# Second layer's attention normalisation and final affine: VectorE intermediates moved from SBUF to PSUM

A Trainium2 kernel in raw Bass, reviewed for correctness before it was run.

## The reference

~~~python
import numpy as np
import jax
import jax.numpy as jnp
def _softmax(x, axis=-1):
    return jax.nn.softmax(x, axis=axis)
def _gelu(x):
    return jax.nn.gelu(x, approximate=True)
def _silu(x):
    return jax.nn.silu(x)
def _sigmoid(x):
    return jax.nn.sigmoid(x)
def _layernorm(x, axis=-1, eps=1e-05):
    m = jnp.mean(x, axis=axis, keepdims=True)
    v = jnp.var(x, axis=axis, keepdims=True)
    return (x - m) / jnp.sqrt(v + eps)
def _scatter_add(tgt, idx, src, axis=0):
    return tgt.at[idx].add(src)
def _segment_sum(src, seg, n):
    return jax.ops.segment_sum(src, seg, n)
kernel_name = 'mk_gnn_preln_d2_gnn_r8_095f28'
def setup_inputs(seed: int=0):
    np.random.seed(seed)
    _w = jnp.asarray
    def _rec_inputs():
        import jax
        import jax.numpy as jnp
        _gk = jax.random.key(seed)
        x = -0.0002117 + 1 * jax.random.normal(jax.random.fold_in(_gk, 1), (6250, 512), jnp.float32)
        src = jax.random.randint(jax.random.fold_in(_gk, 2), (100000,), 0, 6250, jnp.int32)
        dst = jax.random.randint(jax.random.fold_in(_gk, 3), (100000,), 0, 6250, jnp.int32)
        _o = jnp.argsort(dst, stable=True)
        src = src[_o]
        dst = dst[_o]
        return (x, src, dst)
    x, src, dst = _rec_inputs()
    def _L0_gnn_setup():
        import jax, jax.numpy as jnp
        import numpy as np
        N_NODES = 6250
        N_EDGES = 100000
        D_IN = 512
        D_OUT = 512
        EPS = 1e-05
        key = jax.random.key(seed)
        k1, k2, k3, k4, k5 = jax.random.split(key, 5)
        x = jax.random.normal(k1, (N_NODES, D_IN), dtype=jnp.float32)
        edge_index = jax.random.randint(k2, (2, N_EDGES), 0, N_NODES, dtype=jnp.int64)
        s = 1.0 / np.sqrt(D_IN)
        W_l = jax.random.uniform(k3, (D_OUT, D_IN), jnp.float32, -s, s)
        b_l = jnp.zeros((D_OUT,), jnp.float32)
        W_r = jax.random.uniform(k4, (D_OUT, D_IN), jnp.float32, -s, s)
        gamma = jnp.ones((D_OUT,), jnp.float32)
        beta = jnp.zeros((D_OUT,), jnp.float32)
        return {'x': x, 'edge_index': edge_index, 'W_l': W_l, 'b_l': b_l, 'W_r': W_r, 'gamma': gamma, 'beta': beta}
    _L0_gnn_all = _L0_gnn_setup()
    _L0_gnn_in = {k: v for k, v in _L0_gnn_all.items() if k in ('W_l', 'b_l', 'W_r', 'gamma', 'beta')}
    del _L0_gnn_all
    def _L1_gnn_setup():
        import jax, jax.numpy as jnp
        import numpy as np
        N_NODES = 5000
        N_EDGES = 80000
        DIM_H = 512
        N_HEADS = 8
        D_HEAD = DIM_H // N_HEADS
        def _exphormer_attn(x, edge_index, Wq, Wk, Wv):
            N, D = x.shape
            H, d = (N_HEADS, D_HEAD)
            Q = (x @ Wq).reshape(N, H, d)
            K = (x @ Wk).reshape(N, H, d)
            V = (x @ Wv).reshape(N, H, d)
            src, dst = (edge_index[0], edge_index[1])
            scale = np.float32(1.0 / np.sqrt(d))
            score = jnp.einsum('ehd,ehd->eh', K[src], Q[dst]) * scale
            score = jnp.exp(jnp.clip(score, -5.0, 5.0))[..., None]
            msg = V[src] * score
            wV = jax.ops.segment_sum(msg, dst, num_segments=N)
            Z = jax.ops.segment_sum(score, dst, num_segments=N)
            return (wV / (Z + 1e-06)).reshape(N, D)
        key = jax.random.key(seed)
        ks = jax.random.split(key, 8)
        x = jax.random.normal(ks[0], (N_NODES, DIM_H), dtype=jnp.float32)
        edge_index = jax.random.randint(ks[1], (2, N_EDGES), 0, N_NODES, dtype=jnp.int32)
        virt_h = jax.random.normal(ks[2], (1, DIM_H), dtype=jnp.float32)
        virt_edge_index = jnp.zeros((2, 1), dtype=jnp.int32)
        s = 1.0 / np.sqrt(DIM_H)
        Wq = jax.random.normal(ks[3], (DIM_H, DIM_H), dtype=jnp.float32) * s
        Wk = jax.random.normal(ks[4], (DIM_H, DIM_H), dtype=jnp.float32) * s
        Wv = jax.random.normal(ks[5], (DIM_H, DIM_H), dtype=jnp.float32) * s
        bn_gamma = jnp.ones((DIM_H,), dtype=jnp.float32)
        bn_beta = jnp.zeros((DIM_H,), dtype=jnp.float32)
        return {'x': x, 'edge_index': edge_index, 'virt_h': virt_h, 'virt_edge_index': virt_edge_index, 'Wq': Wq, 'Wk': Wk, 'Wv': Wv, 'bn_gamma': bn_gamma, 'bn_beta': bn_beta}
    _L1_gnn_all = _L1_gnn_setup()
    _L1_gnn_in = {k: v for k, v in _L1_gnn_all.items() if k in ('virt_h', 'virt_edge_index', 'Wq', 'Wk', 'Wv', 'bn_gamma', 'bn_beta')}
    del _L1_gnn_all
    return {'x': x, 'src': src, 'dst': dst, 'L0_gnn_W_l': _L0_gnn_in['W_l'], 'L0_gnn_b_l': _L0_gnn_in['b_l'], 'L0_gnn_W_r': _L0_gnn_in['W_r'], 'L0_gnn_gamma': _L0_gnn_in['gamma'], 'L0_gnn_beta': _L0_gnn_in['beta'], 'L1_gnn_virt_h': _L1_gnn_in['virt_h'], 'L1_gnn_virt_edge_index': _L1_gnn_in['virt_edge_index'], 'L1_gnn_Wq': _L1_gnn_in['Wq'], 'L1_gnn_Wk': _L1_gnn_in['Wk'], 'L1_gnn_Wv': _L1_gnn_in['Wv'], 'L1_gnn_bn_gamma': _L1_gnn_in['bn_gamma'], 'L1_gnn_bn_beta': _L1_gnn_in['bn_beta']}
def reference(x, src, dst, L0_gnn_W_l, L0_gnn_b_l, L0_gnn_W_r, L0_gnn_gamma, L0_gnn_beta, L1_gnn_virt_h, L1_gnn_virt_edge_index, L1_gnn_Wq, L1_gnn_Wk, L1_gnn_Wv, L1_gnn_bn_gamma, L1_gnn_bn_beta):
    import jax
    import jax.numpy as jnp
    def _L0_gnn_ref(x, edge_index, W_l, b_l, W_r, gamma, beta):
        import jax, jax.numpy as jnp
        import numpy as np
        N_NODES = 6250
        N_EDGES = 100000
        D_IN = 512
        D_OUT = 512
        EPS = 1e-05
        N = x.shape[0]
        src = edge_index[0]
        dst = edge_index[1]
        agg = jax.ops.segment_sum(x[src], dst, num_segments=N)
        deg = jax.ops.segment_sum(jnp.ones_like(dst, jnp.float32), dst, num_segments=N)
        mean_nb = agg / jnp.maximum(deg, 1.0)[:, None]
        h = mean_nb @ W_l.T + b_l + x @ W_r.T
        h = jax.nn.relu(h)
        mu = jnp.mean(h, axis=0)
        var = jnp.mean((h - mu) ** 2, axis=0)
        out = (h - mu) * jax.lax.rsqrt(var + EPS) * gamma + beta
        return out
    def _L1_gnn_ref(x, edge_index, virt_h, virt_edge_index, Wq, Wk, Wv, bn_gamma, bn_beta):
        import jax, jax.numpy as jnp
        import numpy as np
        N_NODES = 5000
        N_EDGES = 80000
        DIM_H = 512
        N_HEADS = 8
        D_HEAD = DIM_H // N_HEADS
        def _exphormer_attn(x, edge_index, Wq, Wk, Wv):
            N, D = x.shape
            H, d = (N_HEADS, D_HEAD)
            Q = (x @ Wq).reshape(N, H, d)
            K = (x @ Wk).reshape(N, H, d)
            V = (x @ Wv).reshape(N, H, d)
            src, dst = (edge_index[0], edge_index[1])
            scale = np.float32(1.0 / np.sqrt(d))
            score = jnp.einsum('ehd,ehd->eh', K[src], Q[dst]) * scale
            score = jnp.exp(jnp.clip(score, -5.0, 5.0))[..., None]
            msg = V[src] * score
            wV = jax.ops.segment_sum(msg, dst, num_segments=N)
            Z = jax.ops.segment_sum(score, dst, num_segments=N)
            return (wV / (Z + 1e-06)).reshape(N, D)
        h_attn = _exphormer_attn(x, edge_index, Wq, Wk, Wv)
        h = x + h_attn
        mean = jnp.mean(h, axis=0)
        var = jnp.mean(jnp.square(h - mean), axis=0)
        return (h - mean) * jax.lax.rsqrt(var + 1e-05) * bn_gamma + bn_beta
    edge_index = jnp.stack([src, dst])
    h = jnp.maximum(_layernorm(x, axis=-1), 0.0)
    x = x + _L0_gnn_ref(h, edge_index, L0_gnn_W_l, L0_gnn_b_l, L0_gnn_W_r, L0_gnn_gamma, L0_gnn_beta)
    h = jnp.maximum(_layernorm(x, axis=-1), 0.0)
    x = x + _L1_gnn_ref(h, edge_index, L1_gnn_virt_h, L1_gnn_virt_edge_index, L1_gnn_Wq, L1_gnn_Wk, L1_gnn_Wv, L1_gnn_bn_gamma, L1_gnn_bn_beta)
    return x
_drawn_inputs = setup_inputs
def setup_inputs(seed=0):
    import zlib
    import numpy as np
    out = dict(_drawn_inputs(seed))
    spreads = {'L0_gnn_b_l': (0.0, 0.1),
     'L0_gnn_gamma': (1.0, 0.2),
     'L0_gnn_beta': (0.0, 0.1),
     'L1_gnn_bn_gamma': (1.0, 0.2),
     'L1_gnn_bn_beta': (0.0, 0.1)}
    factors = {}
    for name, (base, spread) in spreads.items():
        noise = np.random.default_rng([zlib.crc32(name.encode()), seed]).standard_normal(out[name].shape)
        drawn = base * np.exp(spread * noise) if base else spread * noise
        out[name] = jnp.asarray(drawn.astype(out[name].dtype))
    for name, factor in factors.items():
        out[name] = (out[name] * factor).astype(out[name].dtype)
    return out
~~~

## The kernel before

This version passed the check below.

Parts that the change does not touch are left out, as marked.

~~~python
from contextlib import ExitStack
import concourse.bass as bass
from concourse import mybir
F32 = mybir.dt.float32
F32R = mybir.dt.float32r
I32 = mybir.dt.int32
I16 = mybir.dt.int16
F16 = mybir.dt.float16
ALU = mybir.AluOpType
ACT = mybir.ActivationFunctionType
AX = mybir.AxisListType.X
ds = bass.ds
P = 128
EPS = 1e-5
HEADS = 8
def build(nc, x, src, dst, W_l, b_l, W_r, gamma0, beta0, Wq, Wk, Wv, gamma1, beta1, out):
    N, D = x.shape
    E = src.shape[0]
    DH = D // HEADS
    KC = D // P
    WINDOWS = -(-N // P)
    LAST = N - (WINDOWS - 1) * P
    WIDTH = D + HEADS
    G = 2
    GE = G * P
    GROUPS = -(-E // GE)
    U = 8
    H = 2
    ITERS = -(-(GROUPS + WINDOWS - 1) // U)
    STEPS = ITERS * U
    TCH = -(-(STEPS + U) // P)
    TS = TCH * P
    TAIL = (GROUPS + 1) * GE - E
    OUTSIDE = 1 << 14
    PAIRS = WINDOWS // 2
    NB = 4
    FOURS = WINDOWS // NB
    assert WINDOWS * WIDTH < 1 << 15 and N <= OUTSIDE and WINDOWS == 2 * PAIRS + 1 == NB * FOURS + 1 and TS <= 512 and GROUPS <= 512 and D == 512
    src_pad = nc.dram_tensor("src_pad", (GROUPS + 1, GE), I32).ap()
    dst_pad = nc.dram_tensor("dst_pad", (GROUPS + 1, GE), I32).ap()
    y_d = nc.dram_tensor("y_d", (WINDOWS * P, 2 * D), F16).ap()
    h1_d = nc.dram_tensor("h1_d", (WINDOWS * P, D), F32).ap()
    x1_d = nc.dram_tensor("x1_d", (WINDOWS * P, D), F32).ap()
    kv_d = nc.dram_tensor("kv_d", (WINDOWS * P, 2 * D), F32).ap()
    def sb(ctx, name, shape, dt=F32):
        return ctx.enter_context(nc.sbuf_tensor(name, shape, dt))
    def pb(ctx, name, shape):
        return ctx.enter_context(nc.psum_tensor(name, shape, F32))
    life = ExitStack()
    def sem(name):
        return life.enter_context(nc.semaphore(name))
    def sems(name, n):
        return [sem(f"{name}{k}") for k in range(n)]
    with life:
# ... lines 55 to 67 left out
        def alone(eng):
            eng.sem_inc(alone_count, 1)
        def window(w, width=D):
            return sums[:, ds(w * WIDTH, width)]
        def nc_block():
# ... lines 73 to 76 left out
        def prepare():
            with ExitStack() as ctx:
# ... lines 79 to 108 left out
                def _(block):
# ... lines 110 to 123 left out
                    def _(pool):
                        nc.gpsimd.memset(fill[:, 0, :], 0).then_inc(filled, 1)
                        nc.gpsimd.memset(fill[:, 1, :], WINDOWS * P).then_inc(filled, 1)
                        nc.gpsimd.memset(ident[:, :], 0.0).then_inc(made, 1)
                        nc.gpsimd.memset(ones[:, :], 1.0).then_inc(const, 1)
                        exact = dict(allow_small_or_imprecise_dtypes=True)
# ... lines 130 to 132 left out
                        nc.gpsimd.iota(lane[:, :], pattern=[[1, P]], base=0, channel_multiplier=0, **exact).then_inc(const, 1)
                        pool.wait_ge(made, 1)
                        nc.gpsimd.affine_select(out=ident[:, :], in_=ident[:, :], compare_op=ALU.not_equal, fill=1.0,
                                                base=0, pattern=[[-1, P]], channel_multiplier=1).then_inc(const, 1)
# ... lines 137 to 168 left out
                    def _(dve):
                        done = [0]
                        def then(ins):
                            done[0] += 1
                            ins.then_inc(chain, 1)
                            dve.wait_ge(chain, done[0])
                        dve.wait_ge(const, 6)
                        dve.wait_ge(got_first, 16)
# ... lines 177 to 207 left out
        def dense(A_bc, C_bc):
            M = 3
            given = (Wq, Wk, Wv)
            with ExitStack() as ctx:
# ... lines 212 to 244 left out
                def _(block):
                    @block.sync
                    def _(sp):
# ... lines 248 to 251 left out
                        def keep(w, par):
                            sp.wait_ge(h_made, w + 1)
                            sp.dma_start(x1_d[ds(w * P, P), :], x1[:, par, :]).then_inc(kept[par], 16)
                            sp.dma_start(h1_d[ds(w * P, P), :], h[:, par, :]).then_inc(kept[par], 16)
                        def store(w, par):
# ... lines 257 to 284 left out
                    def _(pool):
                        def shift(w, i, par):
                            pool.wait_ge(x_in[par], 16 * (i + 1))
                            nc.gpsimd.tensor_tensor(x_sb[:, par, :], x_sb[:, par, :], C_bc[:, :], ALU.add).then_inc(t_sum, 1)
                        with pool.Fori(0, PAIRS) as i:
                            for par in range(2):
# ... lines 291 to 293 left out
                    def _(dve):
# ... lines 295 to 300 left out
                        dve.wait_ge(grown, 1)
                        nc.vector.tensor_scalar(grow[:, 0, :], norm2, -1.0, float(199 << 23), ALU.mult, ALU.add).then_inc(grown, 1)
                        nc.vector.tensor_scalar(grow[:, 1, :], norm2, float(52 << 23), None, ALU.add).then_inc(grown, 1)
                        dve.wait_ge(grown, 3)
                        for k in range(2):
                            dve.wait_ge(w_in[k], 16)
                            nc.vector.tensor_tensor(w_st[k][:, :, :], w_st[k][:, :, :],
                                                    grow[:, k, :].bitcast(F32).unsqueeze(1).to_broadcast([P, KC, D]),
                                                    ALU.mult).then_inc(w_grown, 1)
                        for k in range(M):
                            for c in range(KC):
                                part_low(k * KC + c, w_st[k % 2][:, c, :], w_lo[:, k, c, :], w_hi[:, k, c, :], w_high, w_split)
                        def statistics(w, i, par):
# ... lines 314 to 325 left out
                            then(nc.vector.bn_aggr(mv[:, :], st[:, :]), 4)
                            nc.vector.tensor_scalar(sd[:, :], mv[:, 1:2], EPS, None, ALU.add).then_inc(var_ready, 1)
                            dve.wait_ge(dev_ready, w + 1)
                            if later(w):
# ... lines 330 to 334 left out
                        def split_h(w, par):
                            if later(w):
                                dve.wait_ge(made, M * (w - 1))
                            part_low(w, ps_t[par][:, :], hT_lo[:, par, :], hT_hi[:, par, :], high, split)
                        def read(w, i, par):
                            dve.wait_ge(made, M * w + 2)
                            if later(w):
                                dve.wait_ge(stored[par], 16 * i)
# ... lines 343 to 364 left out
                    def _(act):
                        act.wait_ge(w_in[0], 16)
                        for c in range(KC):
                            if c >= 2:
                                act.wait_ge(w_normed, c - 1)
                            nc.scalar.activation(x1[:, c % 2, :], w_st[0][:, c, :], ACT.Square).then_inc(w_squared, 1)
                        for k in range(M):
                            for c in range(KC):
# ... lines 373 to 377 left out
                        def norm(w, i, par):
# ... lines 379 to 384 left out
                            nc.scalar.activation(h[:, par, :], x1[:, par, :], ACT.Relu, bias=nb[:, par:par + 1],
                                                 scale=rs[:, par:par + 1]).then_inc(h_made, 1)
                        def high_h(w, par):
                            act.wait_ge(turned, w + 1)
                            if later(w):
                                act.wait_ge(made, M * (w - 1))
                            nc.scalar.copy(hT_hi[:, par, :], ps_t[par][:, :]).then_inc(high, 1)
                        def read(w, i, par):
                            act.wait_ge(made, M * w + M)
                            if later(w):
                                act.wait_ge(stored[par], 16 * i)
# ... lines 396 to 416 left out
                    def _(pe):
                        for c in range(KC):
                            pe.wait_ge(w_squared, c + 1)
                            nc.tensor.matmul(ps_o[1][0][:, :], ones[:, :], x1[:, c % 2, :], start=(c == 0), stop=(c == KC - 1)).then_inc(w_normed, 1)
                        def turn(w, par):
                            pe.wait_ge(h_made, w + 1)
# ... lines 423 to 427 left out
                        def products(w, par):
# ... lines 429 to 432 left out
                            for k in range(M):
                                for c in range(KC):
                                    hi, lo = (t[:, par, c * P:(c + 1) * P] for t in (hT_hi, hT_lo))
                                    for j, (a, b) in enumerate(((hi, w_hi), (hi, w_lo), (lo, w_hi))):
                                        last = nc.tensor.matmul(ps_o[par][k][:, :], a, b[:, k, c, :],
                                                                start=(c == 0 and j == 0), stop=(c == KC - 1 and j == 2))
                                last.then_inc(made, 1)
                        turn(0, 0)
                        pe.wait_ge(w_split, M * KC)
# ... lines 442 to 449 left out
        def embed(w_r16, bias, unscale):
            with ExitStack() as ctx:
# ... lines 452 to 487 left out
                def _(block):
# ... lines 489 to 520 left out
                    def _(dve):
                        done = [0]
                        def then(ins):
                            done[0] += 1
                            ins.then_inc(chain, 1)
                            dve.wait_ge(chain, done[0])
                        for k in range(2):
                            dve.wait_ge(w_in[k], 16)
# ... lines 529 to 535 left out
                        for c in range(KC):
                            nc.vector.tensor_scalar(diag[:, c, :], ident[:, :], base2[:, c:c + 1].bitcast(F32), None, ALU.mult).then_inc(spread, 1)
                        def stats(q, b, buf):
                            nc.vector.bn_stats(st[:, b, :], x_sb[:, buf, b, :]).then_inc(counted, 1)
# ... lines 540 to 542 left out
                        def variances(q, n):
                            dve.wait_ge(joined, q * NB + n)
                            nc.vector.tensor_scalar(sd[:, 0:n], mv[:, 0:n, 1], EPS, None, ALU.add).then_inc(var_ready, 1)
                        def scales(q, buf, n):
                            dve.wait_ge(dev_ready, q + 1)
                            nc.vector.reciprocal(rs[:, buf, 0:n], sd[:, 0:n]).then_inc(scale_ready, 1)
                            dve.wait_ge(scale_ready, q + 1)
                            nc.vector.scalar_tensor_tensor(nb[:, buf, 0:n], mv[:, 0:n, 0], -1.0, rs[:, buf, 0:n],
                                                           ALU.mult, ALU.mult).then_inc(shift_ready, 1)
                        def split_h(w, par):
                            dve.wait_ge(high, w + 1)
                            nc.vector.tensor_tensor(slot(w, 1), ps_t[par][:, :], slot(w, 0), ALU.subtract).then_inc(split, 1)
                        def low_y(w, par):
                            dve.wait_ge(y_high, w + 1)
                            nc.vector.scalar_tensor_tensor(y16[:, par, 1, :], ps_o[par][:, :], 2.0 ** -15, y16[:, par, 0, :],
                                                           ALU.mult, ALU.subtract).then_inc(y_low, 1)
                        dve.wait_ge(x_in[0], 16)
                        for b in range(NB):
# ... lines 561 to 593 left out
                    def _(act):
                        def deviation(q, n):
                            act.wait_ge(var_ready, q + 1)
                            nc.scalar.activation(sd[:, 0:n], sd[:, 0:n], ACT.Sqrt, scale=2.0 ** -20).then_inc(dev_ready, 1)
                        def rectify(w, q, buf, b):
                            act.wait_ge(shift_ready, q + 1)
                            if not below(w, 2):
                                act.wait_ge(turned, w - 1)
                            nc.scalar.activation(h[:, b % 2, :], x_sb[:, buf, b, :], ACT.Relu, bias=nb[:, buf, b:b + 1],
                                                 scale=rs[:, buf, b:b + 1]).then_inc(h_made, 1)
                        def high_h(w, par):
                            act.wait_ge(turned, w + 1)
                            nc.scalar.copy(slot(w, 0), ps_t[par][:, :]).then_inc(high, 1)
                        def high_y(w, par, before):
                            act.wait_ge(made, w + 1)
                            if not below(w, 2):
                                act.wait_ge(stored[par], 16 * before)
                            nc.scalar.activation(y16[:, par, 0, :], ps_o[par][:, :], ACT.Copy, scale=2.0 ** -15).then_inc(y_high, 1)
                        act.wait_ge(grown, 1)
                        for k in range(2):
# ... lines 614 to 642 left out
                    def _(pe):
# ... lines 644 to 664 left out
                        def products(w, par):
# ... lines 666 to 668 left out
                            for c in range(KC):
                                for part, of in ((0, 0), (0, 1), (1, 0)):
                                    last = nc.tensor.matmul(ps_o[par][:, :], slots[:, ds(w * 2 * WIDTH + part * D + c * P, P)], w_l16[:, of, c, :],
                                                            start=(c == 0 and part == of == 0), stop=(c == KC - 1 and part == 1))
                            last.then_inc(made, 1)
                        turn(0, 0)
                        pe.wait_ge(w_split, KC)
# ... lines 676 to 683 left out
        def aggregate(w_r16, bias, S1, S2):
            with ExitStack() as ctx:
# ... lines 686 to 700 left out
                IN_FLUSH = 8
                @nc_block()
                def _(block):
# ... lines 704 to 713 left out
                    def _(dve):
# ... lines 715 to 725 left out
                        def flush(w, at, par, n=P):
# ... lines 727 to 729 left out
                            dve.wait_ge(flushing, base + 1)
                            nc.vector.reciprocal(rd[:, :], rd[:, :]).then_inc(flushing, 1)
                            nc.vector.scalar_tensor_tensor(zb[:, :], psz[:, ds(par, D)], 2.0 ** -15, bias[:, :],
                                                           ALU.mult, ALU.add).then_inc(flushing, 1)
                            dve.wait_ge(flushing, base + 3)
                            nc.vector.scalar_tensor_tensor(pre[:, :], pss[:, ds(par, D)], rd[:, 0:1], zb[:, :],
                                                           ALU.mult, ALU.add).then_inc(flushing, 1)
                            dve.wait_ge(flushing, base + 4)
                            dve.sem_inc(flushed, 1)
                            nc.vector.tensor_scalar(to, pre[:, :], 0.0, None, ALU.max).then_inc(flushing, 1)
                            dve.wait_ge(flushing, base + 5)
                            kept = sums[0:n, ds(at, D)]
                            nc.vector.tensor_tensor(S1[0:n, :], S1[0:n, :], kept, ALU.add).then_inc(flushing, 1)
                            nc.vector.tensor_tensor(sq[0:n, :], kept, kept, ALU.mult).then_inc(flushing, 1)
                            dve.wait_ge(flushing, base + 7)
                            nc.vector.tensor_tensor(S2[0:n, :], S2[0:n, :], sq[0:n, :], ALU.add).then_inc(flushing, 1)
                        def flush_before(s):
                            [new] = load_values(mybir.EngineType.DVE, new_t, s, 1, 1)
# ... lines 748 to 812 left out
        def batch_norm(tag, before, gamma, beta, after):
            with ExitStack() as ctx:
# ... lines 815 to 821 left out
                after(A_bc, C_bc)
        def coefficients(tag, gamma, beta, S1, S2, A_bc, C_bc, unscale=None):
            with ExitStack() as ctx:
                gb = sb(ctx, "gb" + tag, [1, 2, D])
# ... lines 826 to 830 left out
                def _(block):
# ... lines 832 to 843 left out
                    def _(dve):
                        done = [0]
                        def then(ins):
                            done[0] += 1
                            ins.then_inc(chain, 1)
                            dve.wait_ge(chain, done[0])
                        dve.wait_ge(tot, 1)
                        then(nc.vector.tensor_scalar(mu[:, :], ps_s[0][:, :], 1.0 / N, None, ALU.mult))
# ... lines 852 to 854 left out
                        if unscale is not None:
                            then(nc.vector.tensor_tensor(var[:, :], var[:, :], unscale[:, :], ALU.mult))
                            then(nc.vector.tensor_tensor(var[:, :], var[:, :], unscale[:, :], ALU.mult))
                        nc.vector.tensor_scalar(var[:, :], var[:, :], 0.0, EPS, ALU.max, ALU.add).then_inc(var_ready, 1)
                        dve.wait_ge(dev_ready, 1)
                        then(nc.vector.reciprocal(var[:, :], var[:, :]))
# ... lines 861 to 870 left out
        def attend():
            HA = 5
            AHEAD = 4
            with ExitStack() as ctx:
# ... lines 875 to 887 left out
                reduced, clipped, weighed, by_act, by_dve = (
                    sem("reduced"), sem("clipped"), sem("weighed"), sem("scaled_by_act"), sem("scaled_by_dve"))
                ps_made, high = sem("ps_made1"), sem("weights_high")
                slots = sums[:, :].bitcast(F16)
                def steps(i, u, delta):
                    s = i * U + u + delta
# ... lines 894 to 897 left out
                def _(block):
# ... lines 899 to 920 left out
                    def _(act):
# ... lines 922 to 926 left out
                        def weigh(s, i, u):
# ... lines 928 to 932 left out
                            for g in range(G):
                                for h in range(HA):
                                    v = kv[:, u, g, D + h * DH:D + (h + 1) * DH]
                                    last = nc.scalar.mul(v, v, wgt[:, u, g * HEADS + h:g * HEADS + h + 1])
                            last.then_inc(by_act, 1)
                        def at(i, u):
# ... lines 939 to 944 left out
                    def _(dve):
                        dve.sem_inc(multiplied, 2)
                        def one_hot(s, i, u):
                            dve.wait_ge(ps_made, s + 1)
                            nc.vector.tensor_tensor(hot[:, u, :, :], lane[:, :].unsqueeze(1).to_broadcast([P, G, P]),
                                                    rel_t[:, ds(s * G, G)].unsqueeze(2).to_broadcast([P, G, P]),
                                                    ALU.is_equal).then_inc(hot_made, 1)
                        def multiply(s, i, u):
                            dve.wait_ge(rows_in[u], 16 * G * (i + 1))
                            dve.wait_ge(expanded, AHEAD + s + 1)
                            k = kv[:, u, :, 0:D]
                            nc.vector.tensor_tensor(k, k, ps_q[u % 2][:, :].rearrange("p (g d) -> p g d", g=G), ALU.mult).then_inc(multiplied, 1)
                        def scale(s, i, u):
                            dve.wait_ge(weighed, s + 1)
                            v = kv[:, u, :, D + HA * DH:2 * D].rearrange("p g (h d) -> p g h d", d=DH)
                            w = wgt[:, u, :].rearrange("p (g h) -> p g h", g=G)[:, :, HA:HEADS]
                            nc.vector.tensor_tensor(v, v, w.unsqueeze(3).to_broadcast([P, G, HEADS - HA, DH]), ALU.mult)
                            dve.wait_ge(high, s + 1)
                            nc.vector.tensor_tensor(parts[:, u % 4, :, 1, :], wgt[:, u, :].rearrange("p (g h) -> p g h", g=G),
                                                    parts[:, u % 4, :, 0, :].bitcast(F32), ALU.subtract).then_inc(by_dve, 1)
                        def reduce(s, i, u):
                            dve.wait_ge(multiplied, s + 3)
                            nc.vector.tensor_reduce(score[:, u, :].rearrange("p (g h) -> p g h", g=G),
                                                    kv[:, u, :, 0:D].rearrange("p g (h d) -> p g h d", h=HEADS),
                                                    AX, ALU.add).then_inc(reduced, 1)
                        def clip(s, i, u):
                            dve.wait_ge(reduced, s + 1)
                            nc.vector.tensor_scalar(score[:, u, :], score[:, u, :], -5.0, 5.0, ALU.max, ALU.min).then_inc(clipped, 1)
                        def flush(at, par):
                            nc.vector.tensor_reduce(sums[:, ds(at + D, HEADS)], psc[:, 0:2 * HEADS].rearrange("p (t h) -> p h t", t=2),
                                                    AX, ALU.add)
                            nc.vector.tensor_copy(sums[:, ds(at, D)], pss[:, ds(par, D)])
                        def flush_ended(s, i, u):
                            if not isinstance(s, int) or s:
                                [new] = load_values(mybir.EngineType.DVE, new_t, s, 1, 1)
                                with dve.If(new):
                                    [at] = load_values(mybir.EngineType.DVE, col_t, s - 1, 1, (WINDOWS - 1) * WIDTH)
                                    [par] = load_values(mybir.EngineType.DVE, par_t, s - 1, 1, D)
                                    dve.wait_ge(ps_made, s + U)
                                    alone(dve)
                                    flush(at, par)
                        def at(i, u):
                            if step := steps(i, u, 0):
                                multiply(*step)
                            if step := steps(i, u, -1):
                                scale(*step)
                            if step := steps(i, u, 0):
                                reduce(*step)
# ... lines 993 to 1001 left out
                        dve.wait_ge(ps_made, U + STEPS)
                        flush((WINDOWS - 1) * WIDTH, (WINDOWS - 1) % 2 * D)
                    @block.tensor
                    def _(pe):
# ... lines 1006 to 1008 left out
                            pe.wait_ge(hot_made, s + 1)
                            pe.wait_ge(copied, s + 1)
                            for g in range(G):
                                last = nc.tensor.transpose(ps_h[:, g * P:(g + 1) * P], hot[:, u, g, :].bitcast(F32), ident[:, :])
                            last.then_inc(turned, 1)
                        def expand(s, i, u):
                            [col] = load_values(mybir.EngineType.PE, col_t, s, 1, (WINDOWS - 1) * WIDTH)
                            pe.wait_ge(copied, s + 2)
                            pe.wait_ge(multiplied, s + 1)
                            for g in range(G):
                                for k in range(2):
                                    last = nc.tensor.matmul(ps_q[u % 2][:, g * D:(g + 1) * D], hotT[:, u % 2, g * P:(g + 1) * P],
                                                            slots[:, ds(col * 2 + k * D, D)], start=(k == 0), stop=(k == 1))
                            last.then_inc(expanded, 1)
                        def total(s, i, u):
                            [par] = load_values(mybir.EngineType.PE, par_t, s, 1, D)
                            [new] = load_values(mybir.EngineType.PE, new_t, s, 1, 1)
                            pe.wait_ge(clipped, s + 1)
                            with pe.If(new):
                                nc.tensor.matmul(pss[:, ds(par, D)], zero[0:1, 0:P], zero[0:1, :], start=True, stop=False, skip_group_check=True)
                                pe.wait_ge(clipped, s + 2)
                                nc.tensor.matmul(psc[:, 0:2 * HEADS], zero[0:1, 0:P], zero[0:1, 0:2 * HEADS],
                                                 start=True, stop=False, skip_group_check=True)
                            pe.wait_ge(by_act, s + 1)
                            pe.wait_ge(by_dve, s + 1)
                            for g in range(G):
                                nc.tensor.matmul(pss[:, ds(par, D)], hot[:, u, g, :].bitcast(F32), kv[:, u, g, D:2 * D],
                                                 start=False, stop=(g == G - 1), skip_group_check=True)
                            for g in range(G):
                                last = nc.tensor.matmul(psc[:, 0:2 * HEADS], hot[:, u, g, :], parts[:, u % 4, g, :, :].rearrange("p t h -> p (t h)"),
                                                        start=False, stop=(g == G - 1), skip_group_check=True)
                            last.then_inc(ps_made, 1)
                        def at(i, u):
                            if step := steps(i, u, -2):
                                total(*step)
                            if step := steps(i, u, 2):
                                turn(*step)
                            if step := steps(i, u, 1):
                                expand(*step)
                        times(pe, at, -2, 2)
        def attended(S1, S2):
            with ExitStack() as ctx:
                h1 = sb(ctx, "h1b", [P, NB, D])
                sq = sb(ctx, "sq1", [P, NB, D])
                ps_1 = pb(ctx, "ps_1", [P, 512])
                zero2, h_in, inverse, weighted, made, squared, summed1, summed2 = (
                    sem("zeroed_S2"), sems("h_in2", NB), sem("inverse"), sem("weighted"), sem("h_made2"), sem("squared1"),
                    sem("summed1b"), sem("summed2b"))
                @nc_block()
                def _(block):
                    @block.sync
                    def _(sp):
                        def load(w, b):
                            sp.wait_ge(made, w + 1)
                            sp.dma_start(h1[:, b, :], h1_d[ds(w * P, P), :]).then_inc(h_in[b], 16)
                        with sp.Fori(0, FOURS) as i:
                            for b in range(NB):
                                load(NB * i + b, b)
                        load(WINDOWS - 1, 0)
                    @block.gpsimd
                    def _(pool):
                        nc.gpsimd.memset(S2[:, :], 0.0).then_inc(zero2, 1)
                        pool.wait_ge(zero2, 1)
                        def add_square(w, b, n=P):
                            pool.wait_ge(squared, w + 1)
                            nc.gpsimd.tensor_tensor(S2[0:n, :], S2[0:n, :], sq[0:n, b, :], ALU.add).then_inc(summed2, 1)
                            pool.wait_ge(summed2, w + 1)
                        with pool.Fori(0, FOURS) as i:
                            for b in range(NB):
                                add_square(NB * i + b, b)
                        add_square(WINDOWS - 1, 0, LAST)
                    @block.tensor
                    def _(pe):
                        column_sums(pe, ps_1, made, NB, summed1)
                    @block.scalar
                    def _(act):
                        def square(w, b):
                            act.wait_ge(made, w + NB + 1)
                            if not isinstance(w, int) or w >= NB:
                                act.wait_ge(summed2, w - NB + 1)
                            alone(act)
                            nc.scalar.activation(sq[:, b, :], window(w), ACT.Square).then_inc(squared, 1)
                        for w in range(NB):
                            square(w, w)
                        with act.Fori(1, FOURS) as i:
                            for b in range(NB):
                                square(NB * i + b, b)
                        square(WINDOWS - 1, 0)
                    @block.vector
                    def _(dve):
                        dve.sem_inc(made, NB)
                        weights = sums[:, :].rearrange("p (w c) -> p w c", c=WIDTH)[:, :, D:WIDTH]
                        nc.vector.tensor_scalar(weights, weights, 1e-6, None, ALU.add).then_inc(inverse, 1)
                        dve.wait_ge(inverse, 1)
                        nc.vector.reciprocal(weights, weights).then_inc(inverse, 1)
                        dve.wait_ge(inverse, 2)
                        def weight(w):
                            v = window(w).rearrange("p (h d) -> p h d", h=HEADS)
                            z = sums[:, ds(w * WIDTH + D, HEADS)].unsqueeze(2).to_broadcast([P, HEADS, DH])
                            nc.vector.tensor_tensor(v, v, z, ALU.mult).then_inc(weighted, 1)
                        def add_h1(w, i, b):
                            dve.wait_ge(h_in[b], 16 * (i + 1))
                            dve.wait_ge(weighted, w + 1)
                            nc.vector.tensor_tensor(window(w), window(w), h1[:, b, :], ALU.add).then_inc(made, 1)
                        weight(0)
                        with dve.Fori(0, FOURS) as i:
                            for b in range(NB):
                                weight(NB * i + b + 1)
                                add_h1(NB * i + b, i, b)
                        add_h1(WINDOWS - 1, FOURS, 0)
                        dve.wait_ge(summed1, WINDOWS)
                        share_of(S1, ps_1)
        def finish(A_bc, C_bc):
            with ExitStack() as ctx:
                x1 = sb(ctx, "x1b", [P, NB, D])
                o = sb(ctx, "o", [P, NB, D])
                x_in, shifted, scaled, done, stored = sems("x_in3", NB), sem("shifted"), sem("scaled1"), sem("done"), sems("stored_", NB)
                @nc_block()
                def _(block):
                    @block.sync
                    def _(sp):
                        def load(w, b):
                            sp.wait_ge(done, w + 1)
                            sp.dma_start(x1[:, b, :], x1_d[ds(w * P, P), :]).then_inc(x_in[b], 16)
                        with sp.Fori(0, FOURS) as i:
                            for b in range(NB):
                                load(NB * i + b, b)
                        load(WINDOWS - 1, 0)
                    @block.scalar
                    def _(act):
                        def store(w, b, n=P):
                            act.wait_ge(done, w + NB + 1)
                            act.dma_start(out[ds(w * P, n), :], o[0:n, b, :]).then_inc(stored[b], 16)
                        with act.Fori(0, FOURS) as i:
                            for b in range(NB):
                                store(NB * i + b, b)
                        store(WINDOWS - 1, 0, LAST)
                        for b in range(NB):
                            act.wait_ge(stored[b], 16 * (FOURS + (b == 0)))
                    @block.gpsimd
                    def _(pool):
                        def shift(w, i, b):
                            pool.wait_ge(x_in[b], 16 * (i + 1))
                            nc.gpsimd.tensor_tensor(x1[:, b, :], x1[:, b, :], C_bc[:, :], ALU.add).then_inc(shifted, 1)
                        with pool.Fori(0, FOURS) as i:
                            for b in range(NB):
                                shift(NB * i + b, i, b)
                        shift(WINDOWS - 1, FOURS, 0)
                    @block.vector
                    def _(dve):
                        dve.sem_inc(done, NB)
                        def scale(w):
                            nc.vector.tensor_tensor(window(w), window(w), A_bc[:, :], ALU.mult).then_inc(scaled, 1)
                        def add(w, i, b):
                            dve.wait_ge(shifted, w + 1)
                            dve.wait_ge(scaled, w + 1)
                            if not isinstance(i, int) or i:
                                dve.wait_ge(stored[b], 16 * i)
                            nc.vector.tensor_tensor(o[:, b, :], window(w), x1[:, b, :], ALU.add).then_inc(done, 1)
                        scale(0)
                        for w in range(NB):
                            scale(w + 1)
                            add(w, 0, w)
                        with dve.Fori(1, FOURS) as i:
                            for b in range(NB):
                                scale(NB * i + b + 1)
                                add(NB * i + b, i, b)
                        add(WINDOWS - 1, FOURS, 0)
        with early, ExitStack() as layer:
            prepare()
            A_bc = sb(layer, "A_bc0", [P, D])
            C_bc = sb(layer, "C_bc0", [P, D])
            with ExitStack() as front:
                w_r16 = sb(front, "w_r16", [P, 2, KC, D], F16)
                bias = sb(front, "bias", [P, D])
                unscale = sb(front, "unscale", [P, D])
                embed(w_r16, bias, unscale)
                S1 = sb(front, "S10", [P, D])
                S2 = sb(front, "S20", [P, D])
                aggregate(w_r16, bias, S1, S2)
                coefficients("0", gamma0, beta0, S1, S2, A_bc, C_bc, unscale)
            dense(A_bc, C_bc)
        attend()
        batch_norm("1", attended, gamma1, beta1, finish)
def kernel(**inputs):
    import numpy as np
    import concourse.bacc as bacc
    from concourse.bass_utils import run_bass_kernel_spmd
    names = ["x", "src", "dst", "L0_gnn_W_l", "L0_gnn_b_l", "L0_gnn_W_r", "L0_gnn_gamma", "L0_gnn_beta",
             "L1_gnn_Wq", "L1_gnn_Wk", "L1_gnn_Wv", "L1_gnn_bn_gamma", "L1_gnn_bn_beta"]
    nc = bacc.Bacc("TRN2", target_bir_lowering=False, num_devices=1)
    arrays, args = {}, []
    for name in names:
        a = np.ascontiguousarray(inputs[name])
        arrays["in_" + name] = a
        args.append(nc.dram_tensor("in_" + name, a.shape, mybir.dt.from_np(a.dtype), kind="ExternalInput").ap())
    shape = inputs["x"].shape
    result = nc.dram_tensor("result", shape, F32, kind="ExternalOutput").ap()
    build(nc, *args, result)
    r = run_bass_kernel_spmd(nc, [arrays], core_ids=[0])
    return r.results[0]["result"]
~~~

## The change

In `attended` and `finish`, VectorE repeatedly combines two SBUF tensors while GpSimd also reads SBUF, so the two contend for a shared read interface. The change gives each VectorE product and sum one SBUF input and one PSUM input. The inverse weights go to `z`, the scale vector goes to `A_ps`, and each intermediate product goes to one of four rotating PSUM buffers (`ps_v`, `ps_a`). The existing counters `made` and `done` now also guard reuse of these buffers, and the arithmetic is unchanged.

~~~diff
--- before.py
+++ after.py
@@ -1050,8 +1050,10 @@
             with ExitStack() as ctx:
                 h1 = sb(ctx, "h1b", [P, NB, D])
                 sq = sb(ctx, "sq1", [P, NB, D])
                 ps_1 = pb(ctx, "ps_1", [P, 512])
+                z = pb(ctx, "z_inv", [P, WINDOWS * HEADS])
+                ps_v = [pb(ctx, f"ps_v{k}", [P, D]) for k in range(NB)]
                 zero2, h_in, inverse, weighted, made, squared, summed1, summed2 = (
                     sem("zeroed_S2"), sems("h_in2", NB), sem("inverse"), sem("weighted"), sem("h_made2"), sem("squared1"),
                     sem("summed1b"), sem("summed2b"))
                 @nc_block()
@@ -1099,30 +1101,35 @@
                         dve.sem_inc(made, NB)
                         weights = sums[:, :].rearrange("p (w c) -> p w c", c=WIDTH)[:, :, D:WIDTH]
                         nc.vector.tensor_scalar(weights, weights, 1e-6, None, ALU.add).then_inc(inverse, 1)
                         dve.wait_ge(inverse, 1)
-                        nc.vector.reciprocal(weights, weights).then_inc(inverse, 1)
+                        nc.vector.reciprocal(z[:, :].rearrange("p (w h) -> p w h", h=HEADS), weights).then_inc(inverse, 1)
                         dve.wait_ge(inverse, 2)
-                        def weight(w):
+                        def weight(w, b):
+                            dve.wait_ge(made, w + 1)
                             v = window(w).rearrange("p (h d) -> p h d", h=HEADS)
-                            z = sums[:, ds(w * WIDTH + D, HEADS)].unsqueeze(2).to_broadcast([P, HEADS, DH])
-                            nc.vector.tensor_tensor(v, v, z, ALU.mult).then_inc(weighted, 1)
+                            nc.vector.tensor_tensor(ps_v[b][:, :].rearrange("p (h d) -> p h d", h=HEADS), v,
+                                                    z[:, ds(w * HEADS, HEADS)].unsqueeze(2).to_broadcast([P, HEADS, DH]),
+                                                    ALU.mult).then_inc(weighted, 1)
                         def add_h1(w, i, b):
                             dve.wait_ge(h_in[b], 16 * (i + 1))
                             dve.wait_ge(weighted, w + 1)
-                            nc.vector.tensor_tensor(window(w), window(w), h1[:, b, :], ALU.add).then_inc(made, 1)
-                        weight(0)
+                            nc.vector.tensor_tensor(window(w), ps_v[b][:, :], h1[:, b, :], ALU.add).then_inc(made, 1)
+                        weight(0, 0)
                         with dve.Fori(0, FOURS) as i:
                             for b in range(NB):
-                                weight(NB * i + b + 1)
+                                weight(NB * i + b + 1, (b + 1) % NB)
                                 add_h1(NB * i + b, i, b)
                         add_h1(WINDOWS - 1, FOURS, 0)
                         dve.wait_ge(summed1, WINDOWS)
                         share_of(S1, ps_1)
         def finish(A_bc, C_bc):
             with ExitStack() as ctx:
                 x1 = sb(ctx, "x1b", [P, NB, D])
                 o = sb(ctx, "o", [P, NB, D])
+                A_ps = pb(ctx, "A_ps", [P, D])
+                ps_a = [pb(ctx, f"ps_a{k}", [P, D]) for k in range(NB)]
+                A_in = sem("A_in")
                 x_in, shifted, scaled, done, stored = sems("x_in3", NB), sem("shifted"), sem("scaled1"), sem("done"), sems("stored_", NB)
                 @nc_block()
                 def _(block):
                     @block.sync
@@ -1156,23 +1163,26 @@
                         shift(WINDOWS - 1, FOURS, 0)
                     @block.vector
                     def _(dve):
                         dve.sem_inc(done, NB)
-                        def scale(w):
-                            nc.vector.tensor_tensor(window(w), window(w), A_bc[:, :], ALU.mult).then_inc(scaled, 1)
+                        nc.vector.tensor_copy(A_ps[:, :], A_bc[:, :]).then_inc(A_in, 1)
+                        dve.wait_ge(A_in, 1)
+                        def scale(w, b):
+                            dve.wait_ge(done, w + 1)
+                            nc.vector.tensor_tensor(ps_a[b][:, :], window(w), A_ps[:, :], ALU.mult).then_inc(scaled, 1)
                         def add(w, i, b):
                             dve.wait_ge(shifted, w + 1)
                             dve.wait_ge(scaled, w + 1)
                             if not isinstance(i, int) or i:
                                 dve.wait_ge(stored[b], 16 * i)
-                            nc.vector.tensor_tensor(o[:, b, :], window(w), x1[:, b, :], ALU.add).then_inc(done, 1)
-                        scale(0)
+                            nc.vector.tensor_tensor(o[:, b, :], ps_a[b][:, :], x1[:, b, :], ALU.add).then_inc(done, 1)
+                        scale(0, 0)
                         for w in range(NB):
-                            scale(w + 1)
+                            scale(w + 1, (w + 1) % NB)
                             add(w, 0, w)
                         with dve.Fori(1, FOURS) as i:
                             for b in range(NB):
-                                scale(NB * i + b + 1)
+                                scale(NB * i + b + 1, (b + 1) % NB)
                                 add(NB * i + b, i, b)
                         add(WINDOWS - 1, FOURS, 0)
         with early, ExitStack() as layer:
             prepare()
~~~

## The check

The check is the build for the chip, then a run in the instruction-level simulator with its race detector on. The run must end, and the outputs must be finite and agree with the reference within bounds. The ways it can end:

A. it passes
B. a data race: two accesses to the same memory (SBUF, PSUM or DRAM) that nothing orders, a PSUM bank conflict among them
C. a semaphore race: a wait that different increments can meet, or an increment or clear that is not ordered with a wait and can change what the wait sees
D. deadlock or hang: instructions wait on each other for ever, whether the build finds the cycle, the simulator stops, or the run times out
E. NaN or inf turns up in an output or on the way
F. wrong values: finite, but they differ from the reference by more than the check allows
G. a read of memory that was never written or still holds another tile's data, or an access out of bounds
H. the build refuses the kernel: no space, an operand or instruction that the hardware rules do not allow, or a check of the builder such as low-precision accumulation
I. the chip stops the program with an error

## The review, before the run

Sizes: N = 6250 gives WINDOWS = 49, LAST = 106, NB = 4, FOURS = 12 and D = 512.

**Reuse of `ps_v`.** VectorE alone writes and reads it. `weight(w, b)` overwrites the buffer that `add_h1(w - 4)` read, after `dve.wait_ge(made, w + 1)`. `made` starts at 4 through `dve.sem_inc(made, NB)`, and each `add_h1` adds 1. After `add_h1(w - 4)` it is 4 + (w - 4) + 1 = w + 1, which is exactly the wait. For w < 4 the initial 4 is enough.

No deadlock follows. Before `weight(NB*i+b+1)`, the adds up to window NB\*i+b-1 have been issued, so `made` can reach NB\*i+b+4. The wait asks for NB\*i+b+2.

**Buffer index.** Window 4i+b+1 goes to `(b + 1) % NB`, and `add_h1(4i+b)` reads `ps_v[b]`. The tail `add_h1(48, 12, 0)` reads buffer 0, which the trip i = 11, b = 3 wrote as w = 48. All agree.

**Read after write.** `weighted >= w + 1` covers `weight(w)`, with `weight(w + 1)` in flight behind it on the same in-order engine, as before. The store into `window(w)` follows the read of that window through the same wait. `z` is ordered by `inverse >= 2`.

**Other users of `made`.** SP's reload of `h1[:, b, :]`, ACT's `square` and PE's `column_sums` see the same count: 4 + 49 in total. `square` waits for at most 48 + 4 + 1 = 53, which is met.

**`finish`.** `scale(w, b)` waits for `done >= w + 1`, which is `add(w - 4)`. `scale(4, 0)` needs `done` at 5, and `add(0)` precedes it in program order. `A_ps` is ordered by `A_in`. The guards on `o` and `x1` are unchanged. The last add waits for `stored[0]` at 16\*12, and twelve earlier stores supply it.

**One PSUM input per instruction.** The Trainium skill's PSUM page says a VectorE instruction given two PSUM tensor inputs reads the second as zeros. `weight` has window + `z`, `add_h1` has `ps_v` + `h1`, `scale` has window + `A_ps`, and `add` has `ps_a` + `x1`. Each has exactly one. All PSUM writes are 4-byte fp32, so the narrow-write rule does not apply.

**Bank collisions.** In `attended` PE writes only `ps_1`, a full 2 KiB bank. ACT reads `window(w)` and writes `sq`, both SBUF; GpSimd stays in SBUF. In `finish` only VectorE touches PSUM. VectorE's new PSUM tensors and PE's `ps_1` are therefore in different banks.

**Space and alignment.** `z` is 392 fp32 = 1568 bytes. `attended` needs at most six banks and `finish` five, against eight. If the allocator does not round `z` up to a bank, each `ps_v` straddles two banks. Only VectorE uses those, no matmul targets them, and `multiply` in `attend` already reads `ps_q` over two banks. `ps_1` comes first and keeps its own bank.

**PSUM from earlier blocks.** The new first writes land where `attend` and `coefficients` had tensors. Both functions already relied on block ordering: `finish` used `A_bc` and `C_bc` with no wait, and `attended` read the last `flush` of `sums` with no wait.

**Shapes and registers.** The reciprocal output `(w h) -> w h` is [128, 49, 8], like `weights`. `z[:, ds(w * HEADS, HEADS)]` ends at 49\*8 = 392. Register-held PSUM offsets on VectorE already occur in `pss[:, ds(par, D)]`.

**Numerics and initialisation.** The operations run in the same order on fp32 values. All 128 partitions and 512 columns of each buffer are written before they are read. The weight columns of `sums` now hold Z + 1e-6 instead of its inverse; in the code shown nothing reads them afterwards, since `window` defaults to D columns.

**Least trusted place.** The allocations come first: the odd size of `z`, the new names (`ps_a0`, `ps_v0`, `A_in`) against left-out declarations, and one more semaphore in a long-lived set. Next is `weight`, which now has a register-valued wait ahead of two register-addressed inputs. The old `add_h1` already had such a wait before register-addressed operands.

A 83%, B 4%, C 2%, D 1%, E 1%, F 2%, G 1%, H 5%, I 1%.

Forecast: A.

## The result

The version passed the check. It also gave the right result on a Trainium2 chip.

## An earlier try

An earlier version of this change failed with a data race:

~~~text
RaceCondition: Single-core race (core 0)
WRITE(ps_v0) without proper synchronization with prior op READ(ps_v0) which is DVE instruction #4388, but this WRITE is only synchronized with DVE instructions through #4386.
Prior Instruction I-14009 : DVE TensorTensor out=[dt.float32@sums_set:R[DVE_tmp_14014][[25480, 128], [1, 512]]] in=[dt.float32@ps_v0_set:[[512, 128], [1, 512]], dt.float32@h1b_set:[[2048, 128], [1, 512]]] op=AluOpType.add  update:S[h_made2]++1
Current Instruction I-14016 : DVE TensorTensor out=[dt.float32@ps_v0_set:[[512, 128], [1, 512]]] in=[dt.float32@sums_set:R[DVE_tmp_14023][[25480, 128], [1, 512]], dt.float32@z_inv_set:R[DVE_tmp_14029][[392, 128], [1, 8], [0, 64]]] op=AluOpType.mult  update:S[weighted]++1
~~~

From that version to this one:

~~~diff
--- before.py
+++ after.py
@@ -1046,19 +1046,19 @@
                             if step := steps(i, u, 1):
                                 expand(*step)
                         times(pe, at, -2, 2)
         def attended(S1, S2):
             with ExitStack() as ctx:
                 h1 = sb(ctx, "h1b", [P, NB, D])
                 sq = sb(ctx, "sq1", [P, NB, D])
                 ps_1 = pb(ctx, "ps_1", [P, 512])
                 z = pb(ctx, "z_inv", [P, WINDOWS * HEADS])
-                ps_v = [pb(ctx, f"ps_v{k}", [P, D]) for k in range(2)]
+                ps_v = [pb(ctx, f"ps_v{k}", [P, D]) for k in range(NB)]
                 zero2, h_in, inverse, weighted, made, squared, summed1, summed2 = (
                     sem("zeroed_S2"), sems("h_in2", NB), sem("inverse"), sem("weighted"), sem("h_made2"), sem("squared1"),
                     sem("summed1b"), sem("summed2b"))
                 @nc_block()
                 def _(block):
                     @block.sync
                     def _(sp):
                         def load(w, b):
                             sp.wait_ge(made, w + 1)
@@ -1098,41 +1098,42 @@
                         square(WINDOWS - 1, 0)
                     @block.vector
                     def _(dve):
                         dve.sem_inc(made, NB)
                         weights = sums[:, :].rearrange("p (w c) -> p w c", c=WIDTH)[:, :, D:WIDTH]
                         nc.vector.tensor_scalar(weights, weights, 1e-6, None, ALU.add).then_inc(inverse, 1)
                         dve.wait_ge(inverse, 1)
                         nc.vector.reciprocal(z[:, :].rearrange("p (w h) -> p w h", h=HEADS), weights).then_inc(inverse, 1)
                         dve.wait_ge(inverse, 2)
-                        def weight(w, par):
+                        def weight(w, b):
+                            dve.wait_ge(made, w + 1)
                             v = window(w).rearrange("p (h d) -> p h d", h=HEADS)
-                            nc.vector.tensor_tensor(ps_v[par][:, :].rearrange("p (h d) -> p h d", h=HEADS), v,
+                            nc.vector.tensor_tensor(ps_v[b][:, :].rearrange("p (h d) -> p h d", h=HEADS), v,
                                                     z[:, ds(w * HEADS, HEADS)].unsqueeze(2).to_broadcast([P, HEADS, DH]),
                                                     ALU.mult).then_inc(weighted, 1)
                         def add_h1(w, i, b):
                             dve.wait_ge(h_in[b], 16 * (i + 1))
                             dve.wait_ge(weighted, w + 1)
-                            nc.vector.tensor_tensor(window(w), ps_v[b % 2][:, :], h1[:, b, :], ALU.add).then_inc(made, 1)
+                            nc.vector.tensor_tensor(window(w), ps_v[b][:, :], h1[:, b, :], ALU.add).then_inc(made, 1)
                         weight(0, 0)
                         with dve.Fori(0, FOURS) as i:
                             for b in range(NB):
-                                weight(NB * i + b + 1, (b + 1) % 2)
+                                weight(NB * i + b + 1, (b + 1) % NB)
                                 add_h1(NB * i + b, i, b)
                         add_h1(WINDOWS - 1, FOURS, 0)
                         dve.wait_ge(summed1, WINDOWS)
                         share_of(S1, ps_1)
         def finish(A_bc, C_bc):
             with ExitStack() as ctx:
                 x1 = sb(ctx, "x1b", [P, NB, D])
                 o = sb(ctx, "o", [P, NB, D])
                 A_ps = pb(ctx, "A_ps", [P, D])
-                ps_a = [pb(ctx, f"ps_a{k}", [P, D]) for k in range(2)]
+                ps_a = [pb(ctx, f"ps_a{k}", [P, D]) for k in range(NB)]
                 A_in = sem("A_in")
                 x_in, shifted, scaled, done, stored = sems("x_in3", NB), sem("shifted"), sem("scaled1"), sem("done"), sems("stored_", NB)
                 @nc_block()
                 def _(block):
                     @block.sync
                     def _(sp):
                         def load(w, b):
                             sp.wait_ge(done, w + 1)
                             sp.dma_start(x1[:, b, :], x1_d[ds(w * P, P), :]).then_inc(x_in[b], 16)
@@ -1159,33 +1160,34 @@
                         with pool.Fori(0, FOURS) as i:
                             for b in range(NB):
                                 shift(NB * i + b, i, b)
                         shift(WINDOWS - 1, FOURS, 0)
                     @block.vector
                     def _(dve):
                         dve.sem_inc(done, NB)
                         nc.vector.tensor_copy(A_ps[:, :], A_bc[:, :]).then_inc(A_in, 1)
                         dve.wait_ge(A_in, 1)
-                        def scale(w, par):
-                            nc.vector.tensor_tensor(ps_a[par][:, :], window(w), A_ps[:, :], ALU.mult).then_inc(scaled, 1)
+                        def scale(w, b):
+                            dve.wait_ge(done, w + 1)
+                            nc.vector.tensor_tensor(ps_a[b][:, :], window(w), A_ps[:, :], ALU.mult).then_inc(scaled, 1)
                         def add(w, i, b):
                             dve.wait_ge(shifted, w + 1)
                             dve.wait_ge(scaled, w + 1)
                             if not isinstance(i, int) or i:
                                 dve.wait_ge(stored[b], 16 * i)
-                            nc.vector.tensor_tensor(o[:, b, :], ps_a[b % 2][:, :], x1[:, b, :], ALU.add).then_inc(done, 1)
+                            nc.vector.tensor_tensor(o[:, b, :], ps_a[b][:, :], x1[:, b, :], ALU.add).then_inc(done, 1)
                         scale(0, 0)
                         for w in range(NB):
-                            scale(w + 1, (w + 1) % 2)
+                            scale(w + 1, (w + 1) % NB)
                             add(w, 0, w)
                         with dve.Fori(1, FOURS) as i:
                             for b in range(NB):
-                                scale(NB * i + b + 1, (b + 1) % 2)
+                                scale(NB * i + b + 1, (b + 1) % NB)
                                 add(NB * i + b, i, b)
                         add(WINDOWS - 1, FOURS, 0)
         with early, ExitStack() as layer:
             prepare()
             A_bc = sb(layer, "A_bc0", [P, D])
             C_bc = sb(layer, "C_bc0", [P, D])
             with ExitStack() as front:
                 w_r16 = sb(front, "w_r16", [P, 2, KC, D], F16)
                 bias = sb(front, "bias", [P, D])
~~~

## Why

**What the earlier try shows.** It had two `ps_v` buffers and no wait at the head of `weight`. In code order VectorE issued `weight(0)`, `weight(1)`, `add_h1(0)`, `weight(2)`. `weight(2)` writes buffer (1 + 1) % 2 = 0, which `add_h1(0)` has just read.

The only recent same-engine wait was `dve.wait_ge(weighted, w + 1)` inside `add_h1(0)`, and it covers `weight(0)` alone. The detector reported a write to `ps_v0` after a read of `ps_v0`: the read was #4388, and the write was "only synchronized with DVE instructions through #4386". That gap of two fits `weight(0)`, `weight(1)`, `add_h1(0)` in a row, if only those are counted. Whatever the trip, being on one engine did not order the read and the write.

**Why `ps_v` holds now.** There are four buffers, and `weight` starts with `dve.wait_ge(made, w + 1)`. `made` begins at NB = 4 and gains 1 per `add_h1`. It reaches w + 1 when adds 0 to w - 4 are done, and `add_h1(w - 4)` is the last reader of buffer w % 4. For w below 4 the initial value meets the wait and the buffer has no earlier reader.

The wait cannot hang. In code order the adds up to w - 2 stand before `weight(w)`, so `made` can reach w + 3. Adds w - 3 and w - 2 may still be in flight.

**Small slips, by the same count (not run).**
- The same wait with two buffers would leave `add_h1(w - 2)` uncovered.
- From w = 1 on, a wait for w + 4 on `made` would never be met: the add that would meet it stands behind `weight(w)` in the same queue.
- A mismatch between `(b + 1) % NB` in the writer and `ps_v[b]` in the reader could read another window's product, or a buffer not yet written.

**Which half of the repair was needed is not settled.** Before `weight(w)`, `add_h1(w - 2)` has already waited for `weight(w - 2)`, which stands after `add_h1(w - 4)` in code order. If the detector treats everything up to the awaited instruction as done, as "through #4386" suggests, four buffers alone might have sufficed. Four buffers without the new wait were not run.

**`finish` has the same shape.** `scale` waits for `done` at w + 1, `done` starts at NB, and `add(w - 4)` is the last reader of `ps_a[w % NB]`. The peeled part writes buffers 0, 1, 2, 3, 0 for windows 0 to 4, and the loop continues from `scale(5, 1)`. The earlier try used two buffers here as well. Only the `ps_v` race is printed, so whether `ps_a` would also have been reported is not shown.

**Constants.** `z` is read only after `dve.wait_ge(inverse, 2)`, and `A_ps` only after `dve.wait_ge(A_in, 1)`.

**PSUM inputs.** Every new `tensor_tensor` has one PSUM input and one SBUF input. By the Trainium skill's page "PSUM — Partial Sum Buffer", a second PSUM tensor input would be read as zeros. A slip that gave one of these instructions two PSUM tensor inputs, if the build let it through, would therefore give wrong values on a chip.

**Banks.** While `ps_v` is in use, PE writes `ps_1`, which is declared before `z` and has 512 fp32 columns, one bank. The six tensors fit the eight banks, and the build accepted them. Their addresses are not printed, so whether `z` was rounded up to a bank is not known.

**Values.** The fp32 arithmetic and its order are as before. The intermediates changed place and a copy of `A_bc` into `A_ps` was added; the outputs agreed with the reference.

## On a chip

This version also gave the right result on a Trainium2 chip, so the open question is margin. The Trainium skill's page "VectorE: DVE Perf Modes" says the drain between two VectorE instructions does not make a same-engine read-after-write safe; it does not measure the write-after-read that the earlier try was stopped for. Whether that earlier try would have given wrong values on a chip, and whether the change saves any time, rests on nothing shown.

## The review in hindsight

The forecast was right. The step that decided it was the count for buffer reuse: "After `add_h1(w - 4)` it is 4 + (w - 4) + 1 = w + 1, which is exactly the wait." That is the hazard on which the earlier try failed, and the review treated it first, together with the check that the wait can be met.

One weak point is the ranking. "Least trusted place" named allocations, names and register-valued waits, and did not name the match of buffer count, the initial NB and w + 1, although buffer reuse is where the earlier try failed. The review also did not ask how much ordering the `weighted` wait already gave, so it did not see that the new wait may be redundant with four buffers.

## What to carry to other kernels

When an in-place update becomes a write to a rotating buffer, the read of that buffer and its next write form a new hazard, even when one engine does both. Find the last reader of each slot and check that a completed wait reaches that reader; program order alone was reported as a race here. Work the count out with the semaphore's starting value and the number of buffers, then, where the waiting engine itself raises the semaphore, check that the wait can be met by instructions that stand before it in the queue.
